# A change to a kernel

A Trainium2 kernel in raw Bass. Each change is traced through the code before it is run; then its result is given, and at the end why.

## The inputs

The reference program's inputs, by name, type and shape:

~~~text
x: float32 [128, 64, 128]
adj: float32 [64, 64]
L0_gnn_Wg0: float32 [128, 128]
L0_gnn_bg0: float32 [128]
L0_gnn_Wg1: float32 [128, 128]
L0_gnn_bg1: float32 [128]
L0_gnn_Wih: float32 [4, 512, 128]
L0_gnn_Whh: float32 [4, 512, 128]
L0_gnn_bih: float32 [4, 512]
L0_gnn_bhh: float32 [4, 512]
L0_ffn_router_w: float32 [32, 128]
L0_ffn_router_b: float32 [32]
L0_ffn_W1: float32 [32, 128, 32]
L0_ffn_b1: float32 [32, 32]
L0_ffn_W2: float32 [32, 32, 128]
L0_ffn_b2: float32 [32, 128]
L1_gnn_W1: float32 [128, 128]
L1_gnn_b1: float32 [128]
L1_gnn_W2: float32 [128, 128]
L1_gnn_b2: float32 [128]
L1_ffn_Wg: float32 [128, 8]
L1_ffn_bg: float32 [8]
L1_ffn_W1: float32 [8, 128, 512]
L1_ffn_b1: float32 [8, 512]
L1_ffn_W2: float32 [8, 512, 128]
L1_ffn_b2: float32 [8, 128]
~~~

## The kernel

This version passes the check below. Parts that the changes do not touch are left out, as marked.

~~~python
from contextlib import ExitStack
import concourse.bass as bass
from concourse import mybir
F32 = mybir.dt.float32
BF16 = mybir.dt.bfloat16
I32 = mybir.dt.int32
ALU = mybir.AluOpType
ACT = mybir.ActivationFunctionType
AX = mybir.AxisListType
P = 128
D = 128
NODES = 64
BATCH = 128
TOK = BATCH * NODES
TILE = 512
NT = TOK // TILE
GROUP = 4
SKIPS = 4
AFTER = 3
E0, H0 = 32, 32
C0 = E0 * H0 // P
E1, H1 = 8, 512
C1 = H1 // P
EPS = 1e-5
SHIFTS = 24
PASSES = 6
PASSES_LSTM = 4
LEAF = 16
SWEEPS = 7
BIG = 2.0 ** 100
class Chain:
    def __init__(self, engine, sem):
        self.engine, self.sem, self.n = engine, sem, 0
    def made(self, ins):
        self.n += 1
        ins.then_inc(self.sem, 1)
        return self.n
    def wait(self, n):
        self.engine.wait_ge(self.sem, n)
    def __call__(self, ins):
        self.wait(self.made(ins))
    def restart(self):
        self.engine.sem_clear(self.sem)
        self.n = 0
def build(nc, xT, adj, adjT, wg, bg0, bg1, wihT, whhT, bih, bhh, rwT, rb, f0w1, f0b1, f0w2, f0b2,
          g1w, g1b1, g1b2, wgate, bgate, f1w1, f1b1, f1w2, f1b2, outT):
    with ExitStack() as ctx:
        def sb(name, shape, dt=F32):
            return ctx.enter_context(nc.sbuf_tensor(name, shape, dt))
        def sem(name):
            return ctx.enter_context(nc.semaphore(name))
        X = sb("X", [P, TOK])
        Hh = sb("Hh", [P, TOK])
        WG = sb("WG", [P, 2, D])
        BG = sb("BG", [P, 2, D])
        WL = sb("WL", [P, 2, SKIPS, 4, D])
        WIH, WHH = WL[:, 0], WL[:, 1]
        BL = sb("BL", [P, 2, SKIPS, 4])
        RW = sb("RW", [P, E0])
        RB = sb("RB", [P, E0])
        W10 = sb("W10", [P, C0, P])
        B10 = sb("B10", [P, C0])
        W20 = sb("W20", [P, C0, D])
# ... lines 64 to 67 left out
        WGATE = sb("WGATE", [P, E1])
        BGATE = sb("BGATE", [P, E1])
        W11 = sb("W11", [P, E1, H1])
        B11 = sb("B11", [P, E1, C1])
        W21 = sb("W21", [P, E1, C1, D])
# ... lines 73 to 76 left out
        ident_b = sb("ident_b", [P, P], BF16)
        ones = sb("ones", [P, P])
        mean_w = sb("mean_w", [P, P])
        iota_e = sb("iota_e", [P, E0])
        iota_k = sb("iota_k", [NODES, SHIFTS])
        iota_p = sb("iota_p", [NODES, 1])
        eps_c = sb("eps_c", [P, 1])
        neg_sel = sb("neg_sel", [E0, C0, P], BF16)
        sel1 = sb("sel1", [3 * E1, E1, P], BF16)
        MIX_A = sb("MIX_A", [P, P])
        MIX_U = sb("MIX_U", [P, P])
        MIX_UT = sb("MIX_UT", [P, P])
        CX = sb("CX", [P, GROUP, TILE])
        SQ = sb("SQ", [P, GROUP, TILE])
        RS = sb("RS", [P, GROUP, TILE])
        NX = sb("NX", [P, GROUP, TILE])
        PS = ctx.enter_context(nc.psum_tensor("PS", [P, 8, TILE], F32))
        LG = sb("LG", [P, GROUP * 4, E0])
        EQ0 = sb("EQ0", [P, GROUP * 4, E0])
        ONE0 = sb("ONE0", [P, GROUP * 4, E0])
        M16 = sb("M16", [P, 6, GROUP * 4])
        OHT = RS[0:E0, :, :]
        NOT0 = WL[0:E0].rearrange("p a s g d -> p (a s g d)").bitcast(BF16)
        ONE1 = sb("ONE1", [P, 2, GROUP * 4, E1])
        WD = sb("WD", [P, 2, GROUP * 4, E1])
        GW3 = sb("GW3", [P, GROUP * 4, E1, 3], BF16)
        WT3 = sb("WT3", [3 * E1, GROUP, TILE], BF16)
        WB, PR = SQ[:, 0:2, :], SQ[:, 2:4, :]
        BLS = sb("BLS", [P, SKIPS, 4])
        GT = (CX, SQ)
        CC, TC, HS = RS[:, 0:2, :], RS[:, 2:4, :], NX[:, 0:2, :]
# ... lines 108 to 110 left out
        ADJ = sb("ADJ", [NODES, NODES])
        ADJT = sb("ADJT", [NODES, NODES])
        mix_zero = sem("mix_zero")
        WLOADS = [
# ... lines 115 to 122 left out
        N_LOADS = len(WLOADS) + 2
        AQ = sb("AQ", [NODES, 2 * NODES])
        COL = sb("COL", [NODES, 2])
        RHS = sb("RHS", [NODES, NODES + 1])
        ROWS = sb("ROWS", [NODES, NODES + 1])
        sc = sb("sc", [NODES, 24])
        VC = sb("VC", [NODES, 4])
        ROWT = sb("ROWT", [NODES, 3, NODES])
        NE2 = sb("NE2", [NODES, 2, NODES])
        TMP = sb("TMP", [NODES, 2, NODES])
        SCRATCH = sb("SCRATCH", [NODES, 15 * 3 * NODES])
        XB = SCRATCH[:, 0:NODES * SHIFTS].rearrange("p (i k) -> p i k", k=SHIFTS)
        LAM = sb("LAM", [NODES, SHIFTS])
        REC = sb("REC", [NODES, SHIFTS])
        ZZ = sb("ZZ", [NODES, 2, NODES])
        V6 = sb("V6", [NODES, 3, 2])
        AE = sb("AE", [NODES, 3])
        SC3 = sb("SC3", [NODES, 3, 3])
        lf = sb("lf", [NODES, 42, LEAF + 1])
        UU = sb("UU", [NODES, 2, NODES])
# ... lines 143 to 148 left out
        N_CONST = 1
        S = {}
        LN = "mean cent sq var sd rec norm "
        for st, names in (("g0", LN + "y1 y1s m1 g y2 y2s m2 out"),
                          ("f0", "res " + LN + "kept lg lgs small oh ohT nots flags hid act o fin relu room bank out"),
                          ("g1", LN + "y1 y1s m1 g y2 y2s m2 out"),
                          ("f1", LN + "lg lgs small gap sig w3 wT wTs hid act wb wbs o prod out")):
            for n in names.split():
                S[st, n] = sem(f"{st}_{n}")
        L = {(p, n): sem(f"lstm{p}_{n}") for p in range(1, SKIPS + 1) for n in ("gate", "act", "fc", "ig", "c", "tc", "h")}
        stored = sem("stored")
        block = ctx.enter_context(nc.Block())
        def tok(t, n=TILE):
            return bass.ds(t * TILE, n)
        def plan(p):
            windows = NODES // p
            batches = {1: 8, 2: 16, 3: 16, 4: 32}[p]
            return windows, batches, BATCH // batches // 2
        def window(p, tile, t):
            windows, batches, _ = plan(p)
            view = Hh[:, bass.ds(tile * (batches * NODES), batches * NODES)].rearrange("q (b n) -> q b n", n=NODES)
            return view[:, :, t:t + (windows - 1) * p + 1:p]
        def wide(x, p):
            windows, batches, _ = plan(p)
            return x[:, 0:windows * batches].rearrange("q (b w) -> q b w", w=windows)
        GATES = (0, 2, 1, 3)
        @block.sync
        def _(sp):
            sp.dma_start(ADJ[:, :], adj).then_inc(ld_adj, 16)
            sp.dma_start(ADJT[:, :], adjT).then_inc(ld_adj, 16)
            for k in range(4):
                sp.dma_start(X[:, k * TOK // 4:(k + 1) * TOK // 4], xT[:, k * TOK // 4:(k + 1) * TOK // 4])\
                  .then_inc(ld_x, 16)
            for dst, src in WLOADS:
                sp.dma_start(dst, src).then_inc(ld_w, 16)
            sp.wait_ge(mix_zero, 1)
            for r in range(2):
                blk = slice(r * NODES, (r + 1) * NODES)
                sp.dma_start(MIX_A[blk, blk], adjT).then_inc(ld_w, 16)
            sp.wait_ge(mixes_ready, 1)
            for m, (mix, u) in enumerate(((MIX_U, 0), (MIX_UT, 1))):
                for r in range(2):
                    blk = slice(r * NODES, (r + 1) * NODES)
                    sp.dma_start(mix[blk, blk], UU[:, u, :]).then_inc(mixes_ready, 16)
            with sp.Fori(0, NT) as t:
                sp.wait_ge(S["f1", "out"], t + 1)
                sp.dma_start(outT[:, tok(t)], X[:, tok(t)]).then_inc(stored, 16)
            sp.wait_ge(stored, 16 * NT)
        @block.gpsimd
        def _(pool):
# ... lines 199 to 208 left out
            g.memset(sel1[:, :, :], 1.0)
# ... lines 210 to 227 left out
            ch(g.affine_select(out=sel1[:, :, :], in_=sel1[:, :, :], compare_op=ALU.is_ge, fill=0.0, base=0,
                               pattern=[[-3, E1], [0, P]], channel_multiplier=1))
            ch(g.affine_select(out=sel1[:, :, :], in_=sel1[:, :, :], compare_op=ALU.is_gt, fill=0.0, base=3,
                               pattern=[[3, E1], [0, P]], channel_multiplier=-1))
            g.drain().then_inc(consts, 1)
            g.nop().then_inc(mix_zero, 1)
            for p in range(1, SKIPS + 1):
                windows, batches, pairs = plan(p)
# ... lines 236 to 257 left out
            with pool.Fori(0, NT // GROUP) as i:
                for u in range(GROUP):
                    pool.wait_ge(S["f0", "norm"], i * GROUP + u + 1)
                    g.tensor_copy(Hh[:, tok(i * GROUP + u)], NX[:, u, :]).then_inc(S["f0", "kept"], 1)
            g.nop().then_inc(S["f0", "room"], GROUP)
            with pool.Fori(0, NT // GROUP) as i:
                for u in range(GROUP):
                    t = i * GROUP + u
                    pool.wait_ge(S["f0", "relu"], i * GROUP + u + 1)
                    g.tensor_tensor(X[:, tok(t)], X[:, tok(t)], SQ[:, u, :], ALU.add).then_inc(S["f0", "room"], 1)
            pool.wait_ge(S["f0", "room"], GROUP + NT)
            g.nop().then_inc(S["f0", "out"], 1)
        @block.vector
        def _(dve):
            v = nc.vector
            ch = Chain(dve, eig_v)
            dve.wait_ge(consts, N_CONST)
            dve.wait_ge(ld_adj, 32)
            pe_n = [0]
            act_n = [0]
            def ask_pe(ins):
                pe_n[0] += 1
                ins.then_inc(eig_req, 1)
                dve.wait_ge(eig_pe, pe_n[0])
            def root_twice(ins, x, out, tmp):
                act_n[0] += 1
                ins.then_inc(eig_sq, 1)
                dve.wait_ge(eig_act, act_n[0])
                ch(v.reciprocal(tmp, out))
                ch(v.scalar_tensor_tensor(out, tmp, x, out, ALU.mult, ALU.add))
            def s(k):
                return sc[:, k:k + 1]
            def absolute(out, x):
                return v.scalar_tensor_tensor(out, x, -1.0, x, ALU.mult, ALU.max)
# ... lines 292 to 344 left out
            DR, ER, EP = ROWT[:, 0, :], ROWT[:, 1, :], ROWT[:, 2, :]
# ... lines 346 to 357 left out
            def lrow(k, a=0, b=LEAF):
                return lf[:, k, a:b]
            def one(k):
                return lf[:, k, 0:1]
# ... lines 362 to 497 left out
            def at(st, n, g, u=0, per=1):
                dve.wait_ge(S[st, n], g * (GROUP * per) + u + 1)
            def whole(st, n, g):
                dve.wait_ge(S[st, n], g * GROUP + GROUP)
            def centre(st, g):
                for u in range(GROUP):
                    at(st, "mean", g, u)
                    v.tensor_tensor(CX[:, u, :], X[:, tok(g * GROUP + u)], PS[:, u, :], ALU.subtract)\
                     .then_inc(S[st, "cent"], 1)
            def normalise(st, g):
                for u in range(GROUP):
                    at(st, "sd", g, u)
                    v.reciprocal(RS[:, u, :], RS[:, u, :]).then_inc(S[st, "rec"], 1)
                for u in range(GROUP):
                    at(st, "rec", g, u)
                    v.tensor_tensor(NX[:, u, :], CX[:, u, :], RS[:, u, :], ALU.mult).then_inc(S[st, "norm"], 1)
            def blocks(x):
                return x.rearrange("p (q d) -> p q d", q=TILE // P)
            def row_bias(row):
                return row.unsqueeze(1).to_broadcast([P, TILE // P, D])
# ... lines 518 to 528 left out
            def first_of(eq, one, width, peak, source, small):
                iota = iota_e[:, 0:width].unsqueeze(1).to_broadcast([P, GROUP * 4, width])
                def spread(x):
                    return x.unsqueeze(2).to_broadcast([P, GROUP * 4, width])
                small(v.tensor_reduce(M16[:, peak, :], source, AX.X, ALU.max))
                small(v.tensor_tensor(eq, source, spread(M16[:, peak, :]), ALU.is_ge))
                small(v.tensor_tensor(eq, eq, iota, ALU.mult))
                small(v.tensor_reduce(M16[:, 5, :], eq, AX.X, ALU.min))
                small(v.tensor_tensor(one, spread(M16[:, 5, :]), iota, ALU.is_equal))
# ... lines 538 to 558 left out
            CUTS = slice(LEAF - 1, 3 * LEAF, LEAF)
            BELOW = slice(LEAF, 3 * LEAF + 1, LEAF)
            def three(k, per=1):
                return SCRATCH[:, k * 3 * NODES:(k + per) * 3 * NODES].rearrange("p (m j) -> p m j", m=3)
            D3, E3, P3, NE3, QQ, RR = three(0), three(1), three(2), three(3, 2), three(5, 2), three(7, 2)
            GM, EQ, CD, CU, ZD, ZU = (three(k) for k in range(9, 15))
# ... lines 565 to 587 left out
            def ends(t, i):
                return t[:, :, i:2 * NODES - i:last - 2 * i]
# ... lines 590 to 627 left out
            def cut(c, torn, sign, live):
                ch(v.tensor_scalar(s(6), ER[:, c:c + 1], 0.0, 0.5, ALU.is_ge, ALU.subtract))
                ch(v.tensor_scalar(s(6), s(6), 2.0, None, ALU.mult))
                ch(v.scalar_tensor_tensor(s(7), ZD[:, 0, c + 1:c + 2], s(6), ZD[:, 0, c:c + 1], ALU.mult, ALU.add))
                ch(v.tensor_scalar(sign, s(7), 0.0, 0.5, ALU.is_lt, ALU.subtract))
                ch(absolute(ZU[:, 0, 0:2], ZD[:, torn, c:c + 2]))
                ch(v.tensor_reduce(s(7), ZU[:, 0, 0:2], AX.X, ALU.max))
                ch(v.tensor_tensor(s(7), s(7), ER[:, c:c + 1], ALU.mult))
                ch(absolute(s(7), s(7)))
                ch(v.tensor_tensor(live, s(7), s(18), ALU.is_gt))
# ... lines 638 to 644 left out
            def choose(out, a, b, flag):
                ch(v.tensor_tensor(s(2), a, b, ALU.subtract))
                ch(v.scalar_tensor_tensor(out, s(2), flag, b, ALU.mult, ALU.add))
# ... lines 648 to 658 left out
            with dve.Fori(0, NT // GROUP) as g:
                centre("g1", g)
                normalise("g1", g)
                for u in range(GROUP):
                    at("g1", "y1", g, u)
                    v.tensor_copy(SQ[:, u, :], PS[:, u, :]).then_inc(S["g1", "y1s"], 1)
                for u in range(GROUP):
                    at("g1", "y2", g, u)
                    v.tensor_tensor(blocks(SQ[:, u, :]), blocks(PS[:, u, :]), row_bias(G1B2[:, :]), ALU.add)\
                     .then_inc(S["g1", "y2s"], 1)
                for u in range(GROUP):
                    t = g * GROUP + u
                    at("g1", "m2", g, u)
                    v.tensor_tensor(X[:, tok(t)], X[:, tok(t)], PS[:, 4 + u, :], ALU.add).then_inc(S["g1", "out"], 1)
            dve.wait_ge(S["g1", "out"], NT)
            with dve.Fori(0, NT // GROUP) as g:
                dve.sem_clear(S["f1", "small"])
                centre("f1", g)
                normalise("f1", g)
                lg = LG[:, :, 0:E1]
                for u in range(GROUP):
                    at("f1", "lg", g, u)
                    v.tensor_tensor(lg[:, 4 * u:4 * u + 4, :], PS[:, u, 0:4 * E1].rearrange("p (q e) -> p q e", q=4),
                                    BGATE[:, :].unsqueeze(1).to_broadcast([P, 4, E1]), ALU.add)\
                     .then_inc(S["f1", "lgs"], 1)
                whole("f1", "lgs", g)
                small = Chain(dve, S["f1", "small"])
                one, two = ONE1[:, 0, :, :], ONE1[:, 1, :, :]
                first_of(EQ0[:, :, 0:E1], one, E1, 0, lg, small)
                small(v.scalar_tensor_tensor(lg, one, -3e38, lg, ALU.mult, ALU.add))
                first_of(EQ0[:, :, 0:E1], two, E1, 1, lg, small)
                v.tensor_tensor(M16[:, 2, :], M16[:, 0, :], M16[:, 1, :], ALU.subtract).then_inc(S["f1", "gap"], 1)
                dve.wait_ge(S["f1", "sig"], g * 2 + 2)
                for k in range(2):
                    small(v.tensor_tensor(WD[:, k, :, :], ONE1[:, k, :, :],
                                          M16[:, 3 + k, :].unsqueeze(2).to_broadcast([P, GROUP * 4, E1]), ALU.mult))
                wd, rest = WD[:, 0, :, :], WD[:, 1, :, :]
                small(v.tensor_tensor(wd, wd, rest, ALU.add))
                small(v.tensor_copy(GW3[:, :, :, 0], wd))
                small(v.tensor_tensor(rest, wd, GW3[:, :, :, 0], ALU.subtract))
                small(v.tensor_copy(GW3[:, :, :, 1], rest))
                small(v.tensor_tensor(rest, rest, GW3[:, :, :, 1], ALU.subtract))
                v.tensor_copy(GW3[:, :, :, 2], rest).then_inc(S["f1", "w3"], 1)
                for u in range(GROUP):
                    at("f1", "wT", g, u)
                    v.tensor_copy(WT3[:, u, :], PS[0:3 * E1, 4 + u, :]).then_inc(S["f1", "wTs"], 1)
                for u in range(GROUP):
                    t = g * GROUP + u
                    for e in range(E1):
                        k = u * E1 + e
                        at("f1", "o", g, k, E1)
                        at("f1", "wbs", g, k, E1)
                        v.scalar_tensor_tensor(PR[:, e % 2, :], PS[:, 6 + e % 2, :], B21[:, e:e + 1], WB[:, e % 2, :],
                                               ALU.add, ALU.mult).then_inc(S["f1", "prod"], 1)
                        at("f1", "prod", g, k, E1)
                        last = v.tensor_tensor(X[:, tok(t)], X[:, tok(t)], PR[:, e % 2, :], ALU.add)
                        if e == E1 - 1:
                            last.then_inc(S["f1", "out"], 1)
        @block.scalar
        def _(act):
            a = nc.scalar.activation
            for n in range(1 + NODES - 2):
                act.wait_ge(eig_sq, n + 1)
                x, out = (sc[:, 3:4], sc[:, 4:5]) if n == 0 else (sc[:, 8:9], sc[:, 9:10])
                a(out, x, ACT.Sqrt).then_inc(eig_act, 1)
            def at(st, n, g, u=0, per=1):
                act.wait_ge(S[st, n], g * (GROUP * per) + u + 1)
            def squares(st, g):
                for u in range(GROUP):
                    at(st, "cent", g, u)
                    a(SQ[:, u, :], CX[:, u, :], ACT.Square).then_inc(S[st, "sq"], 1)
            def deviations(st, g):
                for u in range(GROUP):
                    at(st, "var", g, u)
                    a(RS[:, u, :], PS[:, 4 + u, :], ACT.Sqrt, bias=eps_c[:, 0:1]).then_inc(S[st, "sd"], 1)
# ... lines 734 to 774 left out
            with act.Fori(0, NT // GROUP) as g:
# ... lines 776 to 778 left out
                for k in range(GROUP * C0 + AFTER):
# ... lines 780 to 785 left out
                    if k >= C0 + AFTER - 1 and (k - AFTER + 1) % C0 == 0:
# ... lines 787 to 790 left out
                        at("f0", "relu", g, u)
                        nc.scalar.nop().then_inc(S["f0", "bank"], 1)
            act.wait_ge(eig_sq, NODES)
            a(SC3[:, 1, :], SC3[:, 0, :], ACT.Sqrt).then_inc(eig_act, 1)
            with act.Fori(0, NT // GROUP) as g:
                squares("g1", g)
                deviations("g1", g)
                for u in range(GROUP):
                    at("g1", "m1", g, u)
                    a(RS[:, u, :], PS[:, 4 + u, :], ACT.Relu, bias=G1B1[:, 0:1]).then_inc(S["g1", "g"], 1)
            with act.Fori(0, NT // GROUP) as g:
                squares("f1", g)
                deviations("f1", g)
                act.wait_ge(S["f1", "gap"], g + 1)
                a(M16[:, 3, :], M16[:, 2, :], ACT.Sigmoid).then_inc(S["f1", "sig"], 1)
                a(M16[:, 4, :], M16[:, 2, :], ACT.Sigmoid, scale=-1.0).then_inc(S["f1", "sig"], 1)
                for k in range(GROUP * E1 * C1):
                    ke, e, c = k // C1, (k // C1) % E1, k % C1
                    if c == 0:
                        at("f1", "wb", g, ke, E1)
                        if ke >= 2:
                            at("f1", "prod", g, ke - 2, E1)
                        a(WB[:, e % 2, :], PS[:, 4 + e % 2, :], ACT.Copy).then_inc(S["f1", "wbs"], 1)
                    at("f1", "hid", g, k, E1 * C1)
                    if ke >= 1:
                        at("f1", "o", g, ke - 1, E1)
                    a(CX[:, k % 4, :], PS[:, k % 4, :], ACT.Gelu, bias=B11[:, e, c:c + 1]).then_inc(S["f1", "act"], 1)
        @block.tensor
        def _(pe):
# ... lines 820 to 823 left out
            def asked():
                requests[0] += 1
                pe.wait_ge(eig_req, requests[0])
            asked()
            mm(PS[0:NODES, 0, 0:NODES], ones[0:NODES, 0:NODES], TMP[:, 1, :], start=True, stop=True).then_inc(eig_pe, 1)
            for _ in range(NODES - 2):
                asked()
# ... lines 831 to 838 left out
            def at(st, n, g, u=0, per=1):
                pe.wait_ge(S[st, n], g * (GROUP * per) + u + 1)
            def moments(st, g):
                for u in range(GROUP):
                    mm(PS[:, u, :], mean_w[:, :], X[:, tok(g * GROUP + u)], start=True, stop=True)\
                        .then_inc(S[st, "mean"], 1)
                for u in range(GROUP):
                    at(st, "sq", g, u)
                    mm(PS[:, 4 + u, :], mean_w[:, :], SQ[:, u, :], start=True, stop=True).then_inc(S[st, "var"], 1)
            def by_tokens(st, g, src, ready, weight, bank, made):
                for u in range(GROUP):
                    at(st, ready, g, u)
                    for q in range(TILE // P):
                        last = mm(PS[:, bank + u, q * P:(q + 1) * P], src[:, u, q * P:(q + 1) * P], weight,
                                  start=True, stop=True)
                    last.then_inc(S[st, made], 1)
            def gnn(st, weights, mixes):
                with pe.Fori(0, NT // GROUP) as g:
                    moments(st, g)
                    by_tokens(st, g, NX, "norm", weights[:, 0, :], 0, "y1")
                    by_tokens(st, g, SQ, "y1s", mixes[0][:, :], 4, "m1")
                    by_tokens(st, g, RS, "g", weights[:, 1, :], 0, "y2")
                    by_tokens(st, g, SQ, "y2s", mixes[1][:, :], 4, "m2")
                    at(st, "out", g, GROUP - 1)
# ... lines 863 to 906 left out
            with pe.Fori(0, NT // GROUP) as g:
                LAG = 2
                for k in range(GROUP * C0 + LAG):
# ... lines 910 to 916 left out
                    if k >= LAG:
# ... lines 918 to 924 left out
                        if c == C0 - 1:
                            at("f0", "flags", g, u)
                            mm(PS[:, 4 + u, :], B20[:, :], OHT[:, u, :], start=False, stop=True)\
                                .then_inc(S["f0", "fin"], 1)
            pe.wait_ge(S["f0", "bank"], GROUP + NT)
            asked()
            mm(PS[0:NODES, 0, 0:NODES], VC[:, 0:1].broadcast_to(sq), I64, start=True, stop=True).then_inc(eig_pe, 1)
            asked()
            mm(PS[0:NODES, 0, 0:NODES], ZZ[:, 0, :], I64, start=True, stop=True).then_inc(eig_pe, 1)
            asked()
            mm(PS[0:NODES, 1, 0:NODES], QT, ZZ[:, 1, :], start=True, stop=True)
            mm(PS[0:NODES, 1, NODES:2 * NODES], ZZ[:, 1, :], QT, start=True, stop=True).then_inc(eig_pe, 1)
            pe.wait_ge(S["f0", "out"], 1)
            pe.wait_ge(mixes_ready, 1 + 4 * 16)
            gnn("g1", G1W, (MIX_U, MIX_UT))
            with pe.Fori(0, NT // GROUP) as g:
                moments("f1", g)
                for u in range(GROUP):
                    at("f1", "norm", g, u)
                    for q in range(TILE // P):
                        last = mm(PS[:, u, q * E1:(q + 1) * E1], NX[:, u, q * P:(q + 1) * P], WGATE[:, :],
                                  start=True, stop=True)
                    last.then_inc(S["f1", "lg"], 1)
                pe.wait_ge(S["f1", "w3"], g + 1)
                for u in range(GROUP):
                    for q in range(TILE // P):
                        last = mm(PS[0:3 * E1, 4 + u, q * P:(q + 1) * P],
                                  GW3[:, 4 * u + q, :, :].rearrange("p e k -> p (e k)"), ident_b[:, :],
                                  start=True, stop=True)
                    last.then_inc(S["f1", "wT"], 1)
                pe.wait_ge(S["f1", "wTs"], g * GROUP + GROUP)
                LAG = 3
                for k in range(GROUP * E1 * C1 + LAG):
                    if k < GROUP * E1 * C1:
                        ke, u, e, c = k // C1, k // C1 // E1, (k // C1) % E1, k % C1
                        if c == 0:
                            if ke >= 2:
                                at("f1", "wbs", g, ke - 2, E1)
                            mm(PS[:, 4 + e % 2, :], sel1[:, e, :], WT3[:, u, :], start=True, stop=True)\
                                .then_inc(S["f1", "wb"], 1)
                        if k >= 4:
                            at("f1", "act", g, k - 4, E1 * C1)
                        mm(PS[:, k % 4, :], W11[:, e, c * P:(c + 1) * P], NX[:, u, :], start=True, stop=True)\
                            .then_inc(S["f1", "hid"], 1)
                    if k >= LAG:
                        j = k - LAG
                        ke, u, e, c = j // C1, j // C1 // E1, (j // C1) % E1, j % C1
                        if c == 0 and ke >= 2:
                            at("f1", "prod", g, ke - 2, E1)
                        at("f1", "act", g, j, E1 * C1)
                        last = mm(PS[:, 6 + e % 2, :], W21[:, e, c, :], CX[:, j % 4, :], start=(c == 0), stop=(c == C1 - 1))
                        if c == C1 - 1:
                            last.then_inc(S["f1", "o"], 1)
                at("f1", "out", g, GROUP - 1)
def kernel(x, adj, L0_gnn_Wg0, L0_gnn_bg0, L0_gnn_Wg1, L0_gnn_bg1, L0_gnn_Wih, L0_gnn_Whh, L0_gnn_bih, L0_gnn_bhh,
           L0_ffn_router_w, L0_ffn_router_b, L0_ffn_W1, L0_ffn_b1, L0_ffn_W2, L0_ffn_b2, L1_gnn_W1, L1_gnn_b1,
           L1_gnn_W2, L1_gnn_b2, L1_ffn_Wg, L1_ffn_bg, L1_ffn_W1, L1_ffn_b1, L1_ffn_W2, L1_ffn_b2):
    import numpy as np
    import concourse.bacc as bacc
    from concourse.bass_utils import run_bass_kernel_spmd
    def n(a):
        return np.asarray(a)
    def lstm_w(w):
        return n(w).transpose(2, 0, 1).reshape(D, SKIPS, 4, D)
    def lstm_b(b):
        return n(b).reshape(SKIPS, 4, D).transpose(2, 0, 1)
    arrays = dict(
        xT=n(x).reshape(TOK, D).T, adj=n(adj), adjT=n(adj).T,
        wg=np.stack([n(L0_gnn_Wg0), n(L0_gnn_Wg1)], axis=1), bg0=n(L0_gnn_bg0), bg1=n(L0_gnn_bg1),
        wihT=lstm_w(L0_gnn_Wih), whhT=lstm_w(L0_gnn_Whh), bih=lstm_b(L0_gnn_bih), bhh=lstm_b(L0_gnn_bhh),
        rwT=n(L0_ffn_router_w).T, rb=n(L0_ffn_router_b),
        f0w1=n(L0_ffn_W1).transpose(1, 0, 2).reshape(D, C0, P),
        f0b1=n(L0_ffn_b1).reshape(C0, P).T,
        f0w2=n(L0_ffn_W2).reshape(C0, P, D).transpose(1, 0, 2), f0b2=n(L0_ffn_b2),
        g1w=np.stack([n(L1_gnn_W1), n(L1_gnn_W2)], axis=1), g1b1=n(L1_gnn_b1).reshape(D, 1), g1b2=n(L1_gnn_b2),
        wgate=n(L1_ffn_Wg), bgate=n(L1_ffn_bg),
        f1w1=n(L1_ffn_W1).transpose(1, 0, 2), f1b1=n(L1_ffn_b1).reshape(E1, C1, P).transpose(2, 0, 1),
        f1w2=n(L1_ffn_W2).reshape(E1, C1, P, D).transpose(2, 0, 1, 3), f1b2=n(L1_ffn_b2).T,
    )
    arrays = {k: np.ascontiguousarray(a) for k, a in arrays.items()}
    nc = bacc.Bacc("TRN2", target_bir_lowering=False, num_devices=1)
    args = [nc.dram_tensor(k, a.shape, mybir.dt.from_np(a.dtype), kind="ExternalInput").ap()
            for k, a in arrays.items()]
    args.append(nc.dram_tensor("outT", (D, TOK), F32, kind="ExternalOutput").ap())
    build(nc, *args)
    r = run_bass_kernel_spmd(nc, [arrays], core_ids=[0])
    return np.ascontiguousarray(r.results[0]["outT"].T).reshape(BATCH, NODES, D)
~~~

## The check

Each version is built for the chip and then run in the instruction-level simulator with its race detector on. The run must end, and the outputs must be finite and agree with the reference within bounds. A version can fail by a data race, a semaphore race, a deadlock, NaN or inf, wrong values, a read of memory that it has not written, or a refusal by the build. The simulator fills memory that was never written with NaN and refuses most reads of bytes that still belong to an earlier tile.

## Change 1, to the kernel above

~~~diff
--- before.py
+++ after.py
@@ -3,6 +3,7 @@
 from concourse import mybir
 F32 = mybir.dt.float32
 BF16 = mybir.dt.bfloat16
+F32R = mybir.dt.float32r
 I32 = mybir.dt.int32
 ALU = mybir.AluOpType
 ACT = mybir.ActivationFunctionType
@@ -14,6 +15,8 @@
 TOK = BATCH * NODES
 TILE = 512
 NT = TOK // TILE
+RING = 4
+LAG = 3
 GROUP = 4
 SKIPS = 4
 AFTER = 3
@@ -50,26 +53,31 @@
         def sem(name):
             return ctx.enter_context(nc.semaphore(name))
         X = sb("X", [P, TOK])
-        Hh = sb("Hh", [P, TOK])
+        with ExitStack() as first:
+            Hh, WL, W11, W21, W10, W20 = (first.enter_context(nc.sbuf_tensor(name, shape, F32)) for name, shape in (
+                ("Hh", [P, TOK]),
+                ("WL", [P, 2, SKIPS, 4, D]),
+                ("W11", [P, E1, H1]), ("W21", [P, E1, C1, D]),
+                ("W10", [P, C0, P]), ("W20", [P, C0, D])))
+        W11H, W21H = sb("W11H", [P, E1, H1], F32R), sb("W21H", [P, E1, C1, D], F32R)
+        W11L = sb("W11L", [P, E1, H1], F32R)
+        NXH, NXL = sb("NXH", [P, GROUP, TILE], F32R), sb("NXL", [P, GROUP, TILE], F32R)
+        HIDH, HIDL = sb("HIDH", [P, RING, TILE], F32R), sb("HIDL", [P, RING, TILE], F32R)
+        W21L = sb("W21L", [P, E1, C1, D], F32R)
         WG = sb("WG", [P, 2, D])
         BG = sb("BG", [P, 2, D])
-        WL = sb("WL", [P, 2, SKIPS, 4, D])
         WIH, WHH = WL[:, 0], WL[:, 1]
         BL = sb("BL", [P, 2, SKIPS, 4])
         RW = sb("RW", [P, E0])
         RB = sb("RB", [P, E0])
-        W10 = sb("W10", [P, C0, P])
         B10 = sb("B10", [P, C0])
-        W20 = sb("W20", [P, C0, D])
         B20 = sb("B20", [E0, D])
         G1W = sb("G1W", [P, 2, D])
         G1B1 = sb("G1B1", [P, 1])
         G1B2 = sb("G1B2", [P, D])
         WGATE = sb("WGATE", [P, E1])
         BGATE = sb("BGATE", [P, E1])
-        W11 = sb("W11", [P, E1, H1])
         B11 = sb("B11", [P, E1, C1])
-        W21 = sb("W21", [P, E1, C1, D])
         B21 = sb("B21", [P, E1])
         ident = sb("ident", [P, P])
         anti = sb("above", [NODES, NODES])
@@ -82,7 +90,7 @@
         iota_p = sb("iota_p", [NODES, 1])
         eps_c = sb("eps_c", [P, 1])
         neg_sel = sb("neg_sel", [E0, C0, P], BF16)
-        sel1 = sb("sel1", [3 * E1, E1, P], BF16)
+        sel1 = sb("sel1", [P, GROUP, E1, P], BF16)
         MIX_A = sb("MIX_A", [P, P])
         MIX_U = sb("MIX_U", [P, P])
         MIX_UT = sb("MIX_UT", [P, P])
@@ -97,10 +105,10 @@
         M16 = sb("M16", [P, 6, GROUP * 4])
         OHT = RS[0:E0, :, :]
         NOT0 = WL[0:E0].rearrange("p a s g d -> p (a s g d)").bitcast(BF16)
-        ONE1 = sb("ONE1", [P, 2, GROUP * 4, E1])
-        WD = sb("WD", [P, 2, GROUP * 4, E1])
-        GW3 = sb("GW3", [P, GROUP * 4, E1, 3], BF16)
-        WT3 = sb("WT3", [3 * E1, GROUP, TILE], BF16)
+        ONE1, WD = (ONE0[:, 8 * k:8 * k + 8, :].rearrange("p b e -> p (b e)")
+                    .rearrange("p (k b e) -> p k b e", k=2, b=GROUP * 4) for k in range(2))
+        GW3 = sb("GW3", [P, TILE // P, GROUP, 32], BF16)
+        WT3 = sb("WT3", [P, TILE], BF16)
         WB, PR = SQ[:, 0:2, :], SQ[:, 2:4, :]
         BLS = sb("BLS", [P, SKIPS, 4])
         GT = (CX, SQ)
@@ -152,7 +160,7 @@
         for st, names in (("g0", LN + "y1 y1s m1 g y2 y2s m2 out"),
                           ("f0", "res " + LN + "kept lg lgs small oh ohT nots flags hid act o fin relu room bank out"),
                           ("g1", LN + "y1 y1s m1 g y2 y2s m2 out"),
-                          ("f1", LN + "lg lgs small gap sig w3 wT wTs hid act wb wbs o prod out")):
+                          ("f1", LN + "vars lg lgs small gap sig w3 wT wTs nxh nxl split hid act low used wb wbs prod out")):
             for n in names.split():
                 S[st, n] = sem(f"{st}_{n}")
         L = {(p, n): sem(f"lstm{p}_{n}") for p in range(1, SKIPS + 1) for n in ("gate", "act", "fc", "ig", "c", "tc", "h")}
@@ -206,7 +214,8 @@
             g.memset(mean_w[:, :], 1.0 / D)
             g.memset(eps_c[:, :], EPS)
             g.memset(neg_sel[:, :, :], -BIG)
-            g.memset(sel1[:, :, :], 1.0)
+            g.memset(sel1[:, :, :, :], 1.0)
+            g.memset(GW3[:, :, :, :], 0.0)
             g.iota(iota_e[:, :], [[1, E0]], base=-64, channel_multiplier=0, allow_small_or_imprecise_dtypes=True)
             g.iota(iota_k[:, :], [[1, SHIFTS]], base=1, channel_multiplier=0, allow_small_or_imprecise_dtypes=True)
             g.iota(iota_p[:, :], [[1, 1]], base=0, channel_multiplier=1, allow_small_or_imprecise_dtypes=True)
@@ -225,10 +234,11 @@
                                pattern=[[P, C0], [1, P]], channel_multiplier=-H0))
             ch(g.affine_select(out=neg_sel[:, :, :], in_=neg_sel[:, :, :], compare_op=ALU.is_gt, fill=0.0, base=H0,
                                pattern=[[-P, C0], [-1, P]], channel_multiplier=H0))
-            ch(g.affine_select(out=sel1[:, :, :], in_=sel1[:, :, :], compare_op=ALU.is_ge, fill=0.0, base=0,
-                               pattern=[[-3, E1], [0, P]], channel_multiplier=1))
-            ch(g.affine_select(out=sel1[:, :, :], in_=sel1[:, :, :], compare_op=ALU.is_gt, fill=0.0, base=3,
-                               pattern=[[3, E1], [0, P]], channel_multiplier=-1))
+            for u in range(GROUP):
+                ch(g.affine_select(out=sel1[:, u, :, :], in_=sel1[:, u, :, :], compare_op=ALU.is_ge, fill=0.0,
+                                   base=-32 * u, pattern=[[-3, E1], [0, P]], channel_multiplier=1))
+                ch(g.affine_select(out=sel1[:, u, :, :], in_=sel1[:, u, :, :], compare_op=ALU.is_gt, fill=0.0,
+                                   base=32 * u + 3, pattern=[[3, E1], [0, P]], channel_multiplier=-1))
             g.drain().then_inc(consts, 1)
             g.nop().then_inc(mix_zero, 1)
             for p in range(1, SKIPS + 1):
@@ -267,6 +277,11 @@
                     g.tensor_tensor(X[:, tok(t)], X[:, tok(t)], SQ[:, u, :], ALU.add).then_inc(S["f0", "room"], 1)
             pool.wait_ge(S["f0", "room"], GROUP + NT)
             g.nop().then_inc(S["f0", "out"], 1)
+            for k, (w, high, low) in enumerate(((W11[:, :, :], W11H[:, :, :], W11L[:, :, :]),
+                                                (W21[:, :, :, :], W21H[:, :, :, :], W21L[:, :, :, :]))):
+                g.tensor_copy(high, w).then_inc(S["f1", "split"], 1)
+                pool.wait_ge(S["f1", "split"], 2 * k + 1)
+                g.tensor_tensor(low, w, high.bitcast(F32), ALU.subtract).then_inc(S["f1", "split"], 1)
         @block.vector
         def _(dve):
             v = nc.vector
@@ -670,50 +685,106 @@
                     t = g * GROUP + u
                     at("g1", "m2", g, u)
                     v.tensor_tensor(X[:, tok(t)], X[:, tok(t)], PS[:, 4 + u, :], ALU.add).then_inc(S["g1", "out"], 1)
-            dve.wait_ge(S["g1", "out"], NT)
-            with dve.Fori(0, NT // GROUP) as g:
-                dve.sem_clear(S["f1", "small"])
-                centre("f1", g)
-                normalise("f1", g)
-                lg = LG[:, :, 0:E1]
-                for u in range(GROUP):
-                    at("f1", "lg", g, u)
-                    v.tensor_tensor(lg[:, 4 * u:4 * u + 4, :], PS[:, u, 0:4 * E1].rearrange("p (q e) -> p q e", q=4),
-                                    BGATE[:, :].unsqueeze(1).to_broadcast([P, 4, E1]), ALU.add)\
-                     .then_inc(S["f1", "lgs"], 1)
-                whole("f1", "lgs", g)
-                small = Chain(dve, S["f1", "small"])
-                one, two = ONE1[:, 0, :, :], ONE1[:, 1, :, :]
-                first_of(EQ0[:, :, 0:E1], one, E1, 0, lg, small)
-                small(v.scalar_tensor_tensor(lg, one, -3e38, lg, ALU.mult, ALU.add))
-                first_of(EQ0[:, :, 0:E1], two, E1, 1, lg, small)
-                v.tensor_tensor(M16[:, 2, :], M16[:, 0, :], M16[:, 1, :], ALU.subtract).then_inc(S["f1", "gap"], 1)
-                dve.wait_ge(S["f1", "sig"], g * 2 + 2)
-                for k in range(2):
-                    small(v.tensor_tensor(WD[:, k, :, :], ONE1[:, k, :, :],
-                                          M16[:, 3 + k, :].unsqueeze(2).to_broadcast([P, GROUP * 4, E1]), ALU.mult))
-                wd, rest = WD[:, 0, :, :], WD[:, 1, :, :]
-                small(v.tensor_tensor(wd, wd, rest, ALU.add))
-                small(v.tensor_copy(GW3[:, :, :, 0], wd))
-                small(v.tensor_tensor(rest, wd, GW3[:, :, :, 0], ALU.subtract))
-                small(v.tensor_copy(GW3[:, :, :, 1], rest))
-                small(v.tensor_tensor(rest, rest, GW3[:, :, :, 1], ALU.subtract))
-                v.tensor_copy(GW3[:, :, :, 2], rest).then_inc(S["f1", "w3"], 1)
-                for u in range(GROUP):
-                    at("f1", "wT", g, u)
-                    v.tensor_copy(WT3[:, u, :], PS[0:3 * E1, 4 + u, :]).then_inc(S["f1", "wTs"], 1)
-                for u in range(GROUP):
-                    t = g * GROUP + u
-                    for e in range(E1):
-                        k = u * E1 + e
-                        at("f1", "o", g, k, E1)
-                        at("f1", "wbs", g, k, E1)
+            lg = LG[:, :, 0:E1]
+            one, two = ONE1[:, 0, :, :], ONE1[:, 1, :, :]
+            wd, rest = WD[:, 0, :, :], WD[:, 1, :, :]
+            eq, peaks = EQ0[:, :, 0:E1], M16
+            iota = iota_e[:, 0:E1].unsqueeze(1).to_broadcast([P, GROUP * 4, E1])
+            def spread(x):
+                return x.unsqueeze(2).to_broadcast([P, GROUP * 4, E1])
+            def by_tile(x):
+                return x.rearrange("p (u q) e -> p u q e", u=GROUP)
+            def part(k):
+                return GW3[:, :, :, k:3 * E1:3].rearrange("p q u e -> p u q e")
+            GATE = (
+                lambda: v.tensor_tensor(lg, PS[:, 3, 0:GROUP * 4 * E1].rearrange("p (q e) -> p q e", e=E1),
+                                        BGATE[:, :].unsqueeze(1).to_broadcast([P, GROUP * 4, E1]), ALU.add),
+                lambda: v.tensor_reduce(peaks[:, 0, :], lg, AX.X, ALU.max),
+                lambda: v.tensor_tensor(eq, lg, spread(peaks[:, 0, :]), ALU.is_ge),
+                lambda: v.tensor_tensor(eq, eq, iota, ALU.mult),
+                lambda: v.tensor_reduce(peaks[:, 5, :], eq, AX.X, ALU.min),
+                lambda: v.tensor_tensor(one, spread(peaks[:, 5, :]), iota, ALU.is_equal),
+                lambda: v.scalar_tensor_tensor(lg, one, -3e38, lg, ALU.mult, ALU.add),
+                lambda: v.tensor_reduce(peaks[:, 1, :], lg, AX.X, ALU.max),
+                lambda: v.tensor_tensor(eq, lg, spread(peaks[:, 1, :]), ALU.is_ge),
+                lambda: v.tensor_tensor(eq, eq, iota, ALU.mult),
+                lambda: v.tensor_reduce(peaks[:, 5, :], eq, AX.X, ALU.min),
+                lambda: v.tensor_tensor(two, spread(peaks[:, 5, :]), iota, ALU.is_equal),
+            )
+            WEIGHTS = (
+                lambda: v.tensor_scalar(peaks[:, 3, :], peaks[:, 4, :], 0.5, 0.5, ALU.mult, ALU.add),
+                lambda: v.tensor_scalar(peaks[:, 4, :], peaks[:, 4, :], -0.5, 0.5, ALU.mult, ALU.add),
+                lambda: v.tensor_tensor(wd, one, spread(peaks[:, 3, :]), ALU.mult),
+                lambda: v.tensor_tensor(rest, two, spread(peaks[:, 4, :]), ALU.mult),
+                lambda: v.tensor_tensor(wd, wd, rest, ALU.add),
+                lambda: v.tensor_copy(part(0), by_tile(wd)),
+                lambda: v.tensor_tensor(by_tile(rest), by_tile(wd), part(0), ALU.subtract),
+                lambda: v.tensor_copy(part(1), by_tile(rest)),
+                lambda: v.tensor_tensor(by_tile(rest), by_tile(rest), part(1), ALU.subtract),
+            )
+            small = Chain(dve, S["f1", "small"])
+            def prepare(k, n):
+                if k == 0:
+                    small.restart()
+                for u in range(GROUP):
+                    if k == 8 * u + 2:
+                        at("f1", "mean", n, u)
+                        v.tensor_tensor(CX[:, u, :], X[:, tok(n * GROUP + u)], PS[:, 3, :], ALU.subtract)\
+                         .then_inc(S["f1", "cent"], 1)
+                    if k == 40 + 3 * u:
+                        at("f1", "sd", n, u)
+                        v.reciprocal(RS[:, u, :], RS[:, u, :]).then_inc(S["f1", "rec"], 1)
+                    if k == 41 + 3 * u:
+                        at("f1", "rec", n, u)
+                        v.tensor_tensor(CX[:, u, :], CX[:, u, :], RS[:, u, :], ALU.mult).then_inc(S["f1", "norm"], 1)
+                    if k == (100, 104, 108, 129)[u]:
+                        at("f1", "nxh", n, u)
+                        v.tensor_tensor(NXL[:, u, :], CX[:, u, :], NXH[:, u, :].bitcast(F32), ALU.subtract)\
+                         .then_inc(S["f1", "nxl"], 1)
+                if k == 56:
+                    dve.wait_ge(S["f1", "lg"], n + 1)
+                if 56 <= k < 56 + len(GATE):
+                    small(GATE[k - 56]())
+                if k == 69:
+                    v.tensor_tensor(peaks[:, 2, :], peaks[:, 0, :], peaks[:, 1, :], ALU.subtract)\
+                     .then_inc(S["f1", "gap"], 1)
+                if k == 76:
+                    dve.wait_ge(S["f1", "sig"], n + 1)
+                if 76 <= k < 76 + len(WEIGHTS):
+                    small(WEIGHTS[k - 76]())
+                if k == 86:
+                    v.tensor_copy(part(2), by_tile(rest)).then_inc(S["f1", "w3"], 1)
+                if k == 128:
+                    dve.wait_ge(S["f1", "wT"], n + 1)
+                    v.tensor_copy(WT3[:, :], PS[:, 3, :]).then_inc(S["f1", "wTs"], 1)
+            CHUNKS = GROUP * E1 * C1
+            def main(g, n):
+                for k in range(CHUNKS + LAG + 2):
+                    if k < CHUNKS:
+                        at("f1", "act", g, k, E1 * C1)
+                        v.tensor_tensor(HIDL[:, k % RING, :], NX[:, k % RING, :], HIDH[:, k % RING, :].bitcast(F32),
+                                        ALU.subtract).then_inc(S["f1", "low"], 1)
+                    ke = (k - LAG - 1) // C1 - 1
+                    if ke >= 0 and (k - LAG - 1) % C1 == 0:
+                        u, e = ke // E1, ke % E1
+                        at("f1", "used", g, ke * C1 + C1 - 1, E1 * C1)
+                        at("f1", "wbs", g, ke, E1)
                         v.scalar_tensor_tensor(PR[:, e % 2, :], PS[:, 6 + e % 2, :], B21[:, e:e + 1], WB[:, e % 2, :],
                                                ALU.add, ALU.mult).then_inc(S["f1", "prod"], 1)
-                        at("f1", "prod", g, k, E1)
-                        last = v.tensor_tensor(X[:, tok(t)], X[:, tok(t)], PR[:, e % 2, :], ALU.add)
+                        at("f1", "prod", g, ke + 2, E1)
+                        last = v.tensor_tensor(X[:, tok(g * GROUP + u)], X[:, tok(g * GROUP + u)], PR[:, e % 2, :], ALU.add)
                         if e == E1 - 1:
                             last.then_inc(S["f1", "out"], 1)
+                    if n is not None:
+                        prepare(k, n)
+            dve.wait_ge(S["g1", "out"], NT)
+            dve.wait_ge(S["f1", "split"], 4)
+            v.nop().then_inc(S["f1", "prod"], 2)
+            for k in range(CHUNKS + 2):
+                prepare(k, 0)
+            with dve.Fori(0, NT // GROUP - 1) as g:
+                main(g, g + 1)
+            main(NT // GROUP - 1, None)
         @block.scalar
         def _(act):
             a = nc.scalar.activation
@@ -798,23 +869,45 @@
                 for u in range(GROUP):
                     at("g1", "m1", g, u)
                     a(RS[:, u, :], PS[:, 4 + u, :], ACT.Relu, bias=G1B1[:, 0:1]).then_inc(S["g1", "g"], 1)
-            with act.Fori(0, NT // GROUP) as g:
-                squares("f1", g)
-                deviations("f1", g)
-                act.wait_ge(S["f1", "gap"], g + 1)
-                a(M16[:, 3, :], M16[:, 2, :], ACT.Sigmoid).then_inc(S["f1", "sig"], 1)
-                a(M16[:, 4, :], M16[:, 2, :], ACT.Sigmoid, scale=-1.0).then_inc(S["f1", "sig"], 1)
-                for k in range(GROUP * E1 * C1):
-                    ke, e, c = k // C1, (k // C1) % E1, k % C1
-                    if c == 0:
-                        at("f1", "wb", g, ke, E1)
-                        if ke >= 2:
-                            at("f1", "prod", g, ke - 2, E1)
-                        a(WB[:, e % 2, :], PS[:, 4 + e % 2, :], ACT.Copy).then_inc(S["f1", "wbs"], 1)
-                    at("f1", "hid", g, k, E1 * C1)
-                    if ke >= 1:
-                        at("f1", "o", g, ke - 1, E1)
-                    a(CX[:, k % 4, :], PS[:, k % 4, :], ACT.Gelu, bias=B11[:, e, c:c + 1]).then_inc(S["f1", "act"], 1)
+            CHUNKS = GROUP * E1 * C1
+            def prepare(k, n):
+                for u in range(GROUP):
+                    if k == 8 * u + 8:
+                        at("f1", "var", n, u)
+                        a(RS[:, u, :], PS[:, 3, :], ACT.Copy).then_inc(S["f1", "vars"], 1)
+                    if k == 8 * u + 4:
+                        at("f1", "cent", n, u)
+                        a(RS[:, u, :], CX[:, u, :], ACT.Square).then_inc(S["f1", "sq"], 1)
+                    if k == 36:
+                        at("f1", "vars", n, u)
+                        a(RS[:, u, :], RS[:, u, :], ACT.Sqrt, bias=eps_c[:, 0:1]).then_inc(S["f1", "sd"], 1)
+                    if k == (98, 102, 106, 128)[u]:
+                        at("f1", "norm", n, u)
+                        a(NXH[:, u, :], CX[:, u, :], ACT.Copy).then_inc(S["f1", "nxh"], 1)
+                if k == 72:
+                    act.wait_ge(S["f1", "gap"], n + 1)
+                    a(M16[:, 4, :], M16[:, 2, :], ACT.Tanh, scale=0.5).then_inc(S["f1", "sig"], 1)
+            def main(g, n):
+                for k in range(CHUNKS + 1):
+                    if k < CHUNKS:
+                        ke, e, c = k // C1, (k // C1) % E1, k % C1
+                        if c == 0:
+                            at("f1", "wb", g, ke, E1)
+                            at("f1", "prod", g, ke, E1)
+                            a(WB[:, e % 2, :], PS[:, 4 + e % 2, :], ACT.Copy).then_inc(S["f1", "wbs"], 1)
+                        at("f1", "hid", g, k, E1 * C1)
+                        if k >= RING:
+                            at("f1", "used", g, k - RING, E1 * C1)
+                        a(HIDH[:, k % RING, :], PS[:, k % 3, :], ACT.Gelu, bias=B11[:, e, c:c + 1])
+                        a(NX[:, k % RING, :], PS[:, k % 3, :], ACT.Gelu, bias=B11[:, e, c:c + 1]).then_inc(S["f1", "act"], 1)
+                    if n is not None:
+                        prepare(k, n)
+            act.wait_ge(S["f1", "split"], 4)
+            for k in range(CHUNKS + 1):
+                prepare(k, 0)
+            with act.Fori(0, NT // GROUP - 1) as g:
+                main(g, g + 1)
+            main(NT // GROUP - 1, None)
         @block.tensor
         def _(pe):
             mm = nc.tensor.matmul
@@ -937,45 +1030,69 @@
             pe.wait_ge(S["f0", "out"], 1)
             pe.wait_ge(mixes_ready, 1 + 4 * 16)
             gnn("g1", G1W, (MIX_U, MIX_UT))
-            with pe.Fori(0, NT // GROUP) as g:
-                moments("f1", g)
-                for u in range(GROUP):
-                    at("f1", "norm", g, u)
-                    for q in range(TILE // P):
-                        last = mm(PS[:, u, q * E1:(q + 1) * E1], NX[:, u, q * P:(q + 1) * P], WGATE[:, :],
+            CHUNKS = GROUP * E1 * C1
+            def product(out, wh, wl, xh, xl, start, stop):
+                mm(out, wh, xh, start=start, stop=False)
+                mm(out, wl, xh, start=False, stop=False)
+                return mm(out, wh, xl, start=False, stop=stop)
+            def prepare(k, n):
+                for u in range(GROUP):
+                    if k == 8 * u + 8 and u + 1 < GROUP or k == 0 and u == GROUP - 1:
+                        m = (u + 1) % GROUP
+                        if m:
+                            at("f1", "vars", n, m - 1)
+                        mm(PS[:, 3, :], mean_w[:, :], X[:, tok(n * GROUP + m)], start=True, stop=True)\
+                            .then_inc(S["f1", "mean"], 1)
+                    if k == 8 * u + 6:
+                        at("f1", "sq", n, u)
+                        mm(PS[:, 3, :], mean_w[:, :], RS[:, u, :], start=True, stop=True).then_inc(S["f1", "var"], 1)
+                if k == 54:
+                    at("f1", "norm", n, GROUP - 1)
+                    for b in range(GROUP * 4):
+                        last = mm(PS[:, 3, b * E1:(b + 1) * E1], CX[:, b // 4, (b % 4) * P:(b % 4 + 1) * P], WGATE[:, :],
                                   start=True, stop=True)
                     last.then_inc(S["f1", "lg"], 1)
-                pe.wait_ge(S["f1", "w3"], g + 1)
-                for u in range(GROUP):
+                if k == CHUNKS - 1:
+                    pe.wait_ge(S["f1", "w3"], n + 1)
                     for q in range(TILE // P):
-                        last = mm(PS[0:3 * E1, 4 + u, q * P:(q + 1) * P],
-                                  GW3[:, 4 * u + q, :, :].rearrange("p e k -> p (e k)"), ident_b[:, :],
+                        last = mm(PS[:, 3, q * P:(q + 1) * P], GW3[:, q, :, :].rearrange("p u k -> p (u k)"), ident_b[:, :],
                                   start=True, stop=True)
                     last.then_inc(S["f1", "wT"], 1)
-                pe.wait_ge(S["f1", "wTs"], g * GROUP + GROUP)
-                LAG = 3
-                for k in range(GROUP * E1 * C1 + LAG):
-                    if k < GROUP * E1 * C1:
+            def main(g, n):
+                for k in range(CHUNKS + LAG):
+                    if k < CHUNKS:
                         ke, u, e, c = k // C1, k // C1 // E1, (k // C1) % E1, k % C1
+                        if k == 0:
+                            pe.wait_ge(S["f1", "wTs"], g + 1)
                         if c == 0:
                             if ke >= 2:
                                 at("f1", "wbs", g, ke - 2, E1)
-                            mm(PS[:, 4 + e % 2, :], sel1[:, e, :], WT3[:, u, :], start=True, stop=True)\
+                            mm(PS[:, 4 + e % 2, :], sel1[:, u, e, :], WT3[:, :], start=True, stop=True)\
                                 .then_inc(S["f1", "wb"], 1)
-                        if k >= 4:
-                            at("f1", "act", g, k - 4, E1 * C1)
-                        mm(PS[:, k % 4, :], W11[:, e, c * P:(c + 1) * P], NX[:, u, :], start=True, stop=True)\
-                            .then_inc(S["f1", "hid"], 1)
+                        if k % (E1 * C1) == 0:
+                            at("f1", "nxl", g, u)
+                        if k >= 3:
+                            at("f1", "act", g, k - 3, E1 * C1)
+                        cols = slice(c * P, (c + 1) * P)
+                        product(PS[:, k % 3, :], W11H[:, e, cols], W11L[:, e, cols], NXH[:, u, :], NXL[:, u, :],
+                                True, True).then_inc(S["f1", "hid"], 1)
                     if k >= LAG:
                         j = k - LAG
-                        ke, u, e, c = j // C1, j // C1 // E1, (j // C1) % E1, j % C1
-                        if c == 0 and ke >= 2:
-                            at("f1", "prod", g, ke - 2, E1)
-                        at("f1", "act", g, j, E1 * C1)
-                        last = mm(PS[:, 6 + e % 2, :], W21[:, e, c, :], CX[:, j % 4, :], start=(c == 0), stop=(c == C1 - 1))
-                        if c == C1 - 1:
-                            last.then_inc(S["f1", "o"], 1)
-                at("f1", "out", g, GROUP - 1)
+                        ke, e, c = j // C1, (j // C1) % E1, j % C1
+                        if c == 0:
+                            at("f1", "prod", g, ke, E1)
+                        at("f1", "low", g, j, E1 * C1)
+                        last = product(PS[:, 6 + e % 2, :], W21H[:, e, c, :], W21L[:, e, c, :],
+                                       HIDH[:, j % RING, :], HIDL[:, j % RING, :], c == 0, c == C1 - 1)
+                        last.then_inc(S["f1", "used"], 1)
+                    if n is not None:
+                        prepare(k, n)
+            pe.wait_ge(S["f1", "split"], 4)
+            for k in range(CHUNKS):
+                prepare(k, 0)
+            with pe.Fori(0, NT // GROUP - 1) as g:
+                main(g, g + 1)
+            main(NT // GROUP - 1, None)
 def kernel(x, adj, L0_gnn_Wg0, L0_gnn_bg0, L0_gnn_Wg1, L0_gnn_bg1, L0_gnn_Wih, L0_gnn_Whh, L0_gnn_bih, L0_gnn_bhh,
            L0_ffn_router_w, L0_ffn_router_b, L0_ffn_W1, L0_ffn_b1, L0_ffn_W2, L0_ffn_b2, L1_gnn_W1, L1_gnn_b1,
            L1_gnn_W2, L1_gnn_b2, L1_ffn_Wg, L1_ffn_bg, L1_ffn_W1, L1_ffn_b1, L1_ffn_W2, L1_ffn_b2):
~~~

### Trace

1. Inventory, in diff order.
   - Constants F32R, RING=4 and a module-level LAG=3.
   - Hh, WL, W11, W21, W10, W20 move into an inner stack `first`; the new F32R buffers W11H, W21H, W11L, NXH, NXL, HIDH, HIDL, W21L follow its exit.
   - sel1 grows to [P,4,8,128]. ONE1 and WD become views of ONE0. GW3 is padded to 32 columns, WT3 is [P,512].
   - f1 semaphores: vars, nxh, nxl, split, low, used are added; o is dropped.
   - Pool: memset of GW3, selects on sel1 per u, four splitting instructions.
   - Vector, Scalar, Tensor: f1 becomes `prepare(k, n)` interleaved with `main(g, n)`. PSUM bank 3 serves preparation, 0-2 hidden, 4-5 gate weights, 6-7 outputs.

2. Overlay. From the start of Hh: Hh 0-32 KiB, WL 32-48, W11 48-64, W21 64-80, W10 80-84, W20 84-88. If the inner stack's bytes are handed out again in order: W11H 0-16, W21H 16-32, W11L 32-48, NXH 48-56, NXL 56-64, HIDH 64-72, HIDL 72-80, W21L 80-96. Do the splits destroy W11 or W21 before reading them? W11H, W21H and W11L land on Hh and WL, and W21L lands on W10, W20 and 8 KiB beyond. Pool starts after `pool.wait_ge(S["f0", "room"], GROUP + NT)`, and its additions waited for every relu, which follows the last expert matmul. NXH to HIDL overwrite W11 and W21 only after `wait_ge(S["f1", "split"], 4)`. Closed.

3. Space. Growth is 8192 (overlay) + 6144 (sel1) - 2048 (ONE1, WD) + 256 (GW3) - 3072 (WT3) = 9472 B. The printed old buffers come to about 200,900 B, so the new sum is about 210,400 B against about 208 KiB. Lines 108-110 and 143-148 are left out, so the total cannot be finished; a small refusal risk remains.

4. Selector and views. The selects keep 0 <= p-32u-3e < 3, matching transposed row 32u+3e+k. GW3's padding is zeroed before `consts`. `part(k)` has 8 columns and three free dims. ONE0[:, 0:8] holds 256 values = 2*16*8. `Chain.restart` clears after every counted increment was waited for. These close.

5. F32R operands. NXH, NXL, HIDH, HIDL and all four weights are written through F32R names; the subtractions read the high parts by `bitcast(F32)`. The three products drop only low times low. No value fault appears.

6. Preparation alone, n=0. Mean 0 at PE k=0, cent at DVE k=2, square at ACT k=4, var at PE k=6, vars at ACT k=8, then mean 1 at PE k=8. sd is at ACT k=36, rec at DVE k=40, last norm at k=50, lg at PE k=54, gap at k=69, Tanh at k=72, weights at 76-84, w3 at 86, wT at PE k=127, WT3 copy at DVE k=128. Each waits only for earlier steps, so the prologue ends. Bank 3 is reread before each rewrite: var follows sq, which follows cent; the next mean follows vars.

7. LAG. Inside the tensor function, `LAG = 2` of f0 is an assignment, so LAG is local there and the old `LAG = 3` before f1 is gone. The nested PE `main` therefore sees 2: 130 trips, product j at k=j+2. Vector uses the module's 3 in its printed lines. Does this lose chunks? k=129 gives j=127, the last. Order changes, coverage does not.

8. Counts of prod. `v.nop().then_inc(S["f1", "prod"], 2)` presets 2, and output number m (from 0) raises it to m+3. In group 0 the Scalar wait `at("f1", "prod", g, ke, E1)` asks for ke+1:
   - ke=0 needs 1, met by the preset.
   - ke=1 needs 2, met by the preset.
   - ke=2 needs 3, so output 0 must be done.

   PE's own wait before j with c=0 has the same form.

9. Hidden ring, first trips. ACT k=0: wb 1, prod 1, hid 1, two Gelus, act=1. DVE k=0: act 1, writes HIDL[0], low=1. PE k=2: prod 1, low 1, product 0, used=1. ACT k=4: ke=1, prod 2 is there, used 1 is there, act=5. PE's hid at k>=3 waits for act k-2, so PE can issue chunk 8 once act=6. ACT k=5, 6, 7 bring act to 8, needing used 2, 3, 4, supplied by PE at k=3, 4, 5 with low 2, 3, 4. All flows up to here.

10. When does DVE make output 0? `ke = (k - LAG - 1) // C1 - 1` with `(k - LAG - 1) % C1 == 0`: k=4 gives -1, skipped; k=8 gives (8-4)//4-1 = 0. So output 0 belongs to trip k=8. The same trip begins earlier with
   `at("f1", "act", g, k, E1 * C1)`,
   a wait for act >= 9, before the HIDL subtraction and before the output instruction.

11. When does act reach 9? Only the second Gelu of ACT trip k=8 raises it from 8. That trip has c=0, ke=2, and first runs
   `at("f1", "prod", g, ke, E1)`,
   a wait for prod >= 3, ahead of the WB copy and both Gelus. prod stands at 2, and only DVE's output 0 raises it to 3. So ACT waits for DVE's output 0, and DVE waits for ACT's chunk 8 before it issues that output.

12. Could something else break the cycle? DVE waits stand in its program order, so output 0 cannot be issued ahead of the act wait. `prepare(8, n)` comes after `main`'s work in the trip and raises neither semaphore. The preset is exactly 2, and the prologue raises neither prod nor act. PE's LAG of 2 only makes used 4 arrive earlier, at k=5; DVE's output is bound by its own trip number. The old code had ACT wait for prod ke-2 while DVE ran no per-chunk act wait, so the cycle is new. It is met on every schedule in group 0.

13. Remaining places. NXH[u] is rewritten at ACT k=98, 102, 106, 128, after hid for chunks 31, 63, 95, 127. WT3 is rewritten after wT, issued behind the last wb matmul. The HIDH Gelu without its own increment precedes the signalling Gelu on ScalarE, whose queue the Trainium skill (ScalarE/VectorE/GpSimdE queues in the PSUM page) calls strict FIFO. No certain race is found ahead of the stop.

14. Weighing. The circular wait at chunk 8 of the first main group is certain: act stuck at 8, prod stuck at 2. A space refusal is possible but unproven, and a race before that point has no support in the printed lines. The forecast is a hang.

Verdict before the run: it deadlocks (chance of passing: 3 in 100).

### Result

The version deadlocked.

~~~text
DeadlockException: Deadlock detected!
simulate(): machine quiescent with 7 timeline(s) still parked — deadlock:
  Core 0: DVE waits for ACT, ACT waits for DVE.
  The program has branches, so an instruction said to be still to come may never run.
  Core 0: DVE is stuck at I-6656 (TensorTensor, kernel.py:765): f1_act (Sem190) is 8 and must be >= 9. ACT I-8933 (Activation, kernel.py:902) adds 1 on each pass of its loop, and ACT is stuck in that loop at I-8990; 255 more instructions would add to it.
  Core 0: ACT is stuck at I-8990 (Activation, kernel.py:897): f1_prod (Sem195) is 2 and must be >= 3. DVE I-6663 (TensorScalarPtr, kernel.py:772) would add 1, but comes 2 instructions after I-6656, where DVE is stuck; 63 more instructions would add to it.
  Core 0: PE is stuck at I-14677 (FusedRegOps, just before kernel.py:1044): f1_vars (Sem177) is 4 and must be >= 5. ACT I-8998 (Activation, kernel.py:877) would add 1, but comes 5 instructions after I-8990, where ACT is stuck; 3 more instructions would add to it.
  Core 0: PL is stuck at I-14547 (EventSemaphore, just after kernel.py:284): barrier_Pool_Activation_PE_DVE_SP_gather (Sem96) is 0 and must be >= 4. SP I-14544 (Drain) would add 1, but comes 5 instructions after I-14550, where SP is stuck; 3 more instructions would add to it.
  Core 0: SP is stuck at I-14550 (FusedRegOps, just before kernel.py:203): f1_out (Sem196) is 0 and must be >= 1. DVE I-6868 (TensorTensor, kernel.py:775) would add 1, but comes 98 instructions after I-6656, where DVE is stuck; 7 more instructions would add to it.
~~~

## Trying a fix

Steps 10 and 11 found this. DVE at line 765 sees `f1_act` at 8 and needs 9; ACT at line 897 sees `f1_prod` at 2 and needs 3. The repair is to issue output 0 before DVE's wait for chunk 8. Moving it to trip 7 does so and keeps ACT's guard on `WB`.

~~~diff
--- before.py
+++ after.py
@@ -765,6 +765,6 @@
                         v.tensor_tensor(HIDL[:, k % RING, :], NX[:, k % RING, :], HIDH[:, k % RING, :].bitcast(F32),
                                         ALU.subtract).then_inc(S["f1", "low"], 1)
-                    ke = (k - LAG - 1) // C1 - 1
-                    if ke >= 0 and (k - LAG - 1) % C1 == 0:
+                    ke = (k - LAG) // C1 - 1
+                    if ke >= 0 and (k - LAG) % C1 == 0:
                         u, e = ke // E1, ke % E1
                         at("f1", "used", g, ke * C1 + C1 - 1, E1 * C1)
~~~

Output ke now comes at trip 4*ke+7, after act 4*ke+8, while ACT needs it only for chunk 4*ke+8. Its own wait, `used` 4*ke+4, is met by PE trip 4*ke+5. The last output falls at k=131, inside the range of 133. Counts and space stay as they were. What remains is a race or a value fault in the interleaved preparation, which the stop at chunk 8 kept from finishing; the recount of its waits finds none. Chance of passing: 86 in 100.

The patched version passed the check.

The run confirms that issuing each output one trip earlier removes the circular wait, and that the patched version builds and passes in the simulator with no race and with values within bounds; the patched version was not run on a chip. It cures the fault: Scalar's guard on `WB` and the overlap of `prepare` with `main` stay. The patch gives up nothing of the change. Trip 132 of `range(CHUNKS + LAG + 2)` is now empty, which is harmless. The check asks for no other mending.

## Why change 1 failed

The rule, from the code and the message: a wait can never be met when the increment that it needs depends, directly or through another engine's wait, on an instruction queued behind it on the waiting engine. Before the change, Vector waited only for `o`, `wbs` and its own `prod` in this loop, so no wait for a later chunk could stand ahead of an output. A chip would hang too (not run); the Trainium skill's page on debugging hangs lists unsatisfiable semaphore waits as a cause.

The trace in hindsight. The forecast was right and reached the real cause; steps 10 and 11 decided it. One slip, in step 11: trip 8 "first runs" the prod wait, but `at("f1", "wb", g, ke, E1)` comes first. It needs wb 3, which Tensor supplies, so the cycle stands.

The growth of 9472 B and the Tensor `LAG` of 2 recount correctly. Step 3 rested on left-out lines; the build finished, so its space doubt is settled. Steps 2, 5 and 13 concern lines that the repair leaves alone, and the patched version passes in the simulator. That does not settle the chip.

To carry over. When a software pipeline gains a per-chunk wait on an engine that also releases a buffer, compute the trip that issues the release and the trip whose producer needs it; the release must not stand behind a wait that only that producer trip, or a later one, can meet.
